# A change to a kernel

A Trainium2 kernel in raw Bass. Each change is traced through the code before it is run; then its result is given, and at the end why.

## The inputs

The reference program's inputs, by name, type and shape:

~~~text
x: float32 [16, 64, 256]
ctx_768: float32 [16, 1024, 192]
L0_xattn_Wq: float32 [256, 256]
L0_xattn_bq: float32 [256]
L0_xattn_Wk: float32 [256, 192]
L0_xattn_bk: float32 [256]
L0_xattn_Wv: float32 [256, 192]
L0_xattn_bv: float32 [256]
L0_attn_w_qkv: float32 [256, 768]
L0_attn_ln_w: float32 [256]
L0_attn_w_proj: float32 [256, 256]
L0_ffn_gate_w: float32 [8, 256]
L0_ffn_w1: float32 [8, 256, 704]
L0_ffn_w2: float32 [8, 704, 256]
L0_ffn_w3: float32 [8, 256, 704]
L0_ffn_sw1: float32 [256, 384]
L0_ffn_sw2: float32 [384, 256]
L0_ffn_sw3: float32 [256, 384]
L1_xattn_Wq: float32 [256, 256]
L1_xattn_bq: float32 [256]
L1_xattn_Wkv: float32 [512, 192]
L1_xattn_bkv: float32 [512]
L1_xattn_Wo: float32 [256, 256]
L1_xattn_bo: float32 [256]
L1_attn_attention_mask: int32 [4, 512]
L1_attn_ln_attn_g: float32 [256]
L1_attn_ln_attn_b: float32 [256]
L1_attn_Wq: float32 [256, 256]
L1_attn_bq: float32 [256]
L1_attn_Wk: float32 [256, 256]
L1_attn_bk: float32 [256]
L1_attn_Wv: float32 [256, 256]
L1_attn_bv: float32 [256]
L1_attn_ln_conv_g: float32 [256]
L1_attn_ln_conv_b: float32 [256]
L1_attn_conv_w: float32 [256, 64, 4]
L1_attn_conv_b: float32 [256]
L1_attn_ln_boom_g: float32 [256]
L1_attn_ln_boom_b: float32 [256]
L1_attn_Wb: float32 [1024, 256]
L1_attn_bb: float32 [1024]
L1_attn_Wu: float32 [256, 1024]
L1_attn_bu: float32 [256]
L1_ffn_router_W: float32 [256, 8]
L1_ffn_router_b: float32 [8]
L1_ffn_W1: float32 [8, 256, 1024]
L1_ffn_b1: float32 [8, 1024]
L1_ffn_W2: float32 [8, 1024, 256]
L1_ffn_b2: float32 [8, 256]
L2_xattn_Wq: float32 [256, 512]
L2_xattn_Wk: float32 [192, 512]
L2_xattn_Wv: float32 [192, 512]
L2_xattn_Wo: float32 [512, 256]
L2_xattn_bo: float32 [256]
L2_attn_theta_log: float32 [128]
L2_attn_nu_log: float32 [128]
L2_attn_gamma_log: float32 [128]
L2_attn_B_re: float32 [128, 256]
L2_attn_B_im: float32 [128, 256]
L2_attn_C_re: float32 [256, 128]
L2_attn_C_im: float32 [256, 128]
L2_attn_D: float32 [256]
L2_ffn_Wg: float32 [256, 8]
L2_ffn_bg: float32 [8]
L2_ffn_W1: float32 [8, 256, 1024]
L2_ffn_W2: float32 [8, 256, 1024]
L2_ffn_W3: float32 [8, 1024, 256]
L3_xattn_Wq: float32 [256, 512]
L3_xattn_Wk: float32 [192, 512]
L3_xattn_Wv: float32 [192, 512]
L3_xattn_Wo: float32 [512, 256]
L3_xattn_bo: float32 [256]
L3_attn_in_proj_w: float32 [256, 1024]
L3_attn_conv_w: float32 [512, 1, 3]
L3_attn_conv_b: float32 [512]
L3_attn_x_proj_w: float32 [512, 544]
L3_attn_dt_proj_w: float32 [512, 512]
L3_attn_dt_proj_b: float32 [512]
L3_attn_out_proj_w: float32 [512, 256]
L3_attn_A_log: float32 [512, 16]
L3_attn_D_param: float32 [512]
L3_ffn_k0: bool [512, 1024]
L3_ffn_k1: bool [1024, 1024]
L3_ffn_k2: bool [1024, 256]
L3_ffn_s0: float32 []
L3_ffn_s1: float32 []
L3_ffn_s2: float32 []
~~~

## The kernel

This version passes the check below. Parts that the changes do not touch are left out, as marked.

~~~python
import concourse.bass as bass
from concourse import mybir
from contextlib import ExitStack
F32 = mybir.dt.float32
BF16 = mybir.dt.bfloat16
U8 = mybir.dt.uint8
I32 = mybir.dt.int32
ALU = mybir.AluOpType
ACT = mybir.ActivationFunctionType
AX = mybir.AxisListType
P = 128
B, S, D = 16, 64, 256
T = B * S
NT = T // P
DC = D // P
SK, CC = 1024, 192
C1 = CC - P
KT = SK // P
HALF = 512
# ... lines 20 to 52 left out
        self.chip, self.nc = chip, chip.nc
# ... lines 54 to 63 left out
    def sbuf(self, *shape, dtype=F32):
        self.chip.names = n = self.chip.names + 1
        return self.stack.enter_context(self.nc.sbuf_tensor(f"buf{n}", list(shape), dtype))
    def psum(self, *shape):
        self.chip.names = n = self.chip.names + 1
        return self.stack.enter_context(self.nc.psum_tensor(f"acc{n}", list(shape), F32))
    def sems(self, n):
        return [self.mine.pop() for _ in range(n)]
# ... lines 72 to 88 left out
    def __init__(self, chip, st, src, twice=False):
# ... lines 90 to 92 left out
    def tile(self, dve, j):
        n = self.n
        dve.bn_stats(self.raw[:, j, :], self.src[:, j, :]).then_inc(self.measured, 1)
        dve.wait_ge(self.measured, 2 * j + 1)
        dve.bn_aggr(n.mv[:, j, :], self.raw[:, j, :]).then_inc(self.measured, 1)
# ... lines 98 to 122 left out
        self.var, self.std, self.rstd, self.shift, self.rstd2, self.shift2 = (sb(P, NT) for _ in range(6))
def idle_products(chip, pe, acc, n):
    for _ in range(n):
# ... lines 126 to 128 left out
def normed_jobs(chip, src, keep, dst, ident, jobs, loads=(), gain=None, twice=False, sets=(), setup=None, early=None,
                at=None, then=None, nbanks=4, also=None, stats=None, own=None):
    nc = chip.nc
    n = chip.norm
    rstd, shift = (n.rstd2, n.shift2) if twice else (n.rstd, n.shift)
    with Stage(chip) as st:
        turned = [[st.psum(P, HALF) for h in range(2)] for c in range(DC)]
# ... lines 136 to 139 left out
        early, then, at = early or {}, then or {}, at or {}
        statistics = Statistics(chip, st, stats) if stats is not None else None
        work = own(st, turned, banks, dve_copied, act_copied, act_steps, statistics) if own is not None else {}
        turn, counts = [], {"act": 0, "dve": 0}
        for _, _, _, on, _ in jobs:
# ... lines 145 to 250 left out
def matmul_jobs(chip, jobs, loads, setup=None, nbanks=6, then=None, stats=None, twice=False, ahead=(), also=None, first=None):
# ... lines 252 to 257 left out
        turn, counts = [], {"act": 0, "dve": 0}
        for _, _, on, _ in jobs:
# ... lines 260 to 337 left out
def halves(h):
    return slice(h * HALF, (h + 1) * HALF)
# ... lines 340 to 344 left out
        self.chip = chip
# ... lines 346 to 354 left out
        chip, par = self.chip, self.par
# ... lines 356 to 359 left out
        act.activation(self.size, self.rate, ACT.Exp, scale=-1.0).then_inc(chip.lam_ready, 1)
# ... lines 361 to 366 left out
        for part in (6.28125, 0.0019350051879882812, 3.0199e-07):
# ... lines 368 to 405 left out
        sb = buffers(chip, es)
# ... lines 407 to 410 left out
        part, drive = [sb(P, HALF) for _ in range(4)], [sb(P, HALF) for _ in range(2)]
# ... lines 412 to 483 left out
    views, at = [], 0
# ... lines 485 to 497 left out
    def sb(*shape, dtype=F32):
        chip.names = n = chip.names + 1
        return es.enter_context(chip.nc.sbuf_tensor(f"buf{n}", list(shape), dtype))
    return sb
def tile(j):
    return slice(j * P, (j + 1) * P)
# ... lines 504 to 510 left out
        sb = buffers(chip, es)
# ... lines 512 to 563 left out
        sb = buffers(chip, es)
# ... lines 565 to 687 left out
        normed_jobs(chip, H, xn, aT, ident, [], gain=gains[:, 1], stats=H, own=pooled)
# ... lines 689 to 695 left out
        normed_jobs(chip, H, xn, aT, ident, jobs, gain=gains[:, 2])
# ... lines 697 to 704 left out
        matmul_jobs(chip, jobs, [], stats=X, ahead=ahead)
# ... lines 706 to 717 left out
        def write(eng, acc, j=j):
# ... lines 719 to 722 left out
    normed_jobs(chip, X, xn, xnT, ident, jobs, loads=loads, then={"dve": lambda dve, done: chip.wait_far(dve)})
class Choice:
# ... lines 725 to 728 left out
        self.both = self.all_by_expert[:, :, :].rearrange("p e j -> p j e")
        self.hit, self.rest, self.ex, self.place = (sb(P, NT, E) for _ in range(4))
        self.part, self.top, self.best = sb(P, K, NT, E), sb(P, NT), sb(P, NT)
# ... lines 732 to 774 left out
    def exponent(self, act):
        return act.activation(self.ex[:, :, :], self.rest[:, :, :], ACT.Exp)
    def weigh(self, c, dve, scale, over_all):
        K = self.K
# ... lines 779 to 795 left out
def routed_experts(chip, X, xn, xnT, ident, logits, K, tables, width, gated, loads_of, ahead, shared=None):
    nc = chip.nc
    bias = not gated
# ... lines 799 to 801 left out
    RING = 4
    with ExitStack() as es:
        sb = buffers(chip, es)
# ... lines 805 to 810 left out
        row, scale = sb(P, K, NT), sb(P, K, NT)
# ... lines 812 to 1111 left out
        sb = buffers(chip, es)
# ... lines 1113 to 1133 left out
        sb = buffers(chip, es)
# ... lines 1135 to 1147 left out
def capacity_experts(chip, X, xn, xnT, ident, w, front, ahead):
# ... lines 1149 to 1151 left out
    CAP = int(T / E * 1.25)
    HC = CAP // 2
    SLOTS = E * CAP
    K = 2
    RING = 4
    with ExitStack() as es:
        sb = buffers(chip, es)
# ... lines 1159 to 1164 left out
        row, scale = sb(P, K, NT), sb(P, K, NT)
# ... lines 1166 to 1171 left out
        def place(c, dve, slot):
            c.link(dve.scalar_tensor_tensor(out=spill[:, :, :], in0=slot, scalar=CAP - 0.5,
                                            in1=firsts[:, E:2 * E].unsqueeze(1).broadcast_to(full),
                                            op0=ALU.is_gt, op1=ALU.mult))
            c.link(dve.tensor_tensor(choice.place[:, :, :], slot, spill[:, :, :], ALU.add))
            c.link(dve.tensor_tensor(choice.place[:, :, :], choice.place[:, :, :],
                                     firsts[:, 0:E].unsqueeze(1).broadcast_to(full), ALU.add))
            choice.rows(c, dve, row)
# ... lines 1180 to 1386 left out
    Wq, bq = front_views(chip, (DC, D), (DC,))
    return (Wq, bq), [(Wq[:, :, :], w["Wq"]), (bq, w["bq"])]
def one_head_xattn(chip, X, xn, xnT, ident, w, front, ahead):
    nc = chip.nc
    PAIRS, RING = NT, 4
    Wq, bq = front
    with ExitStack() as es:
        sb = buffers(chip, es)
        ctx = [[sb(P, KT, CC) for _ in range(2)] for _ in range(RING)]
        ct0, ct1 = [[sb(P, SK) for _ in range(2)] for _ in range(RING)], [[sb(P, HALF) for _ in range(2)] for _ in range(RING)]
        qT, q0, q1 = sb(P, DC, T), sb(P, T), sb(P, T)
        Wk, bk, of_bias = sb(P, DC, 2 * P), sb(P, DC), sb(P, PAIRS)
# ... lines 1399 to 1425 left out
        normed_jobs(chip, X, xn, xnT, ident, jobs, also=load_pairs(1), loads=chip.phases.loads,
                    then={"dve": lambda dve, done: chip.wait_far(dve)})
# ... lines 1428 to 1435 left out
        matmul_jobs(chip, jobs, [], first=chip.phases.exponents,
                    then={"pool": lambda pool, done: chip.phases.angle(pool)}, also=load_pairs(2))
# ... lines 1438 to 1485 left out
                def turn(p):
                    pe.wait_ge(exp_done, p + 1)
                    if p:
                        pe.wait_ge(turned_copied, p)
                    for k in range(KT):
                        ins = pe.transpose(acc_t[:, k, :], probs[p % 2][:, tile(k)], ident[:, :])
                    ins.then_inc(turned, 1)
                def output(p):
                    pe.wait_ge(mixed_copied, p + 1)
                    if p == 0:
                        pe.wait_ge(ones_ready, 1)
                    if p:
                        pe.wait_ge(added, p)
                    pe.matmul(acc_y[:, 0:D], m0[:, :], out0[:, :], start=True, stop=False)
                    pe.matmul(acc_y[:, 0:D], m1[:, :], out1[:, :], start=False, stop=True).then_inc(y_filled, 1)
# ... lines 1501 to 1530 left out
                def exponent(p):
                    act.wait_ge(shift_ready, p + 1)
                    if p >= 2:
                        act.wait_ge(turned, p - 1)
                    act.activation(probs[p % 2][:, :], acc_s[p % 2][:, :], ACT.Exp, bias=shift[:, p:p + 1],
                                   accum_out=total[:, p:p + 1]).then_inc(exp_done, 1)
# ... lines 1537 to 1550 left out
                def largest(p):
                    v = slice(p, p + 1)
                    dve.wait_ge(scored, p + 1)
                    dve.tensor_reduce(negmax[:, v], acc_s[p % 2][:, :], AX.X, ALU.max, negate=True).then_inc(max_ready, 1)
                    dve.wait_ge(max_ready, p + 1)
                    dve.scalar_tensor_tensor(out=shift[:, v], in0=negmax[:, v], scalar=of_bias[:, v], in1=of_bias[:, v],
                                             op0=ALU.subtract, op1=ALU.add).then_inc(shift_ready, 1)
                def keep(p):
                    dve.wait_ge(turned, p + 1)
                    if p >= 2:
                        dve.wait_ge(mixed_filled, p - 1)
                    dve.tensor_copy(probsT[p % 2][:, :, :], acc_t[:, :, :]).then_inc(turned_copied, 1)
# ... lines 1563 to 1570 left out
                def add(p):
                    dve.wait_ge(y_filled, p + 1)
                    dve.tensor_tensor(X[:, p, :], X[:, p, :], acc_y[:, 0:D], ALU.add).then_inc(added, 1)
                    dve.wait_ge(added, p + 1)
                    statistics.tile(dve, p)
# ... lines 1576 to 1625 left out
def attend_eight(chip, X, q0, q1, Wv0, Wv1, Wo, bias, w, ident, ahead):
    nc = chip.nc
    HEADS = 8
    PAIRS = B * 2
    with Stage(chip) as st:
        ctx = [st.sbuf(P, KT, CC) for _ in range(2)]
        ct0, ct1 = [st.sbuf(P, SK) for _ in range(2)], [st.sbuf(P, HALF) for _ in range(2)]
        probs = [st.sbuf(P, SK) for _ in range(4)]
        probsT = [st.sbuf(P, KT, 2 * P) for _ in range(2)]
        m0, m1 = [st.sbuf(P, HEADS, P) for _ in range(2)], [st.sbuf(P, HEADS // 2, P) for _ in range(2)]
        values = st.sbuf(P, HEADS // 2, P)
        negmax, total, inverse = st.sbuf(P, 4), st.sbuf(P, 4), st.sbuf(P, 4)
        acc_s = [st.psum(P, SK) for _ in range(2)]
        acc_t = st.psum(P, KT, P)
        acc_m = st.psum(P, HALF)
        acc_v = st.psum(P, HEADS // 2, P)
        acc_y = acc_v[:, 0:2, :].rearrange("p i t -> p (i t)")
        keys_in, ctx_in = st.sems(2), st.sems(2)
# ... lines 1644 to 1668 left out
        def _(pe):
            def scores(p):
# ... lines 1671 to 1680 left out
                for y in range(2):
                    r = p % 2 * 2 + y
                    for h in range(2):
                        at = slice(h * C1, h * C1 + C1)
# ... lines 1685 to 1687 left out
            def turn(u):
                pe.wait_ge(normed, u + 1)
                if u:
                    pe.wait_ge(turned_copied, u)
                for k in range(KT):
                    ins = pe.transpose(acc_t[:, k, :], probs[u % 4][:, tile(k)], ident[:, :])
                ins.then_inc(turned, 1)
# ... lines 1695 to 1724 left out
            def project_out(g):
                pe.wait_ge(values_ready, g + 1)
                for i in range(HEADS // 2):
                    ins = pe.matmul(acc_y, values[:, i, :], Wo[:, i, :], start=(i == 0), stop=(i == HEADS // 2 - 1))
                ins.then_inc(y_filled, 1)
# ... lines 1730 to 1746 left out
        def _(act):
            def exponent(u):
                act.wait_ge(max_ready, u + 1)
                if u >= 4:
                    act.wait_ge(turned, u - 3)
                act.activation(probs[u % 4][:, :], acc_s[u % 2][:, :], ACT.Exp, bias=negmax[:, u % 4:u % 4 + 1],
                               accum_out=total[:, u % 4:u % 4 + 1]).then_inc(exp_done, 1)
            def keep(p):
                g, e, at = p // 4, p % 2, p // 2 % 2 * S
# ... lines 1756 to 1762 left out
            def keep_values(g):
                act.wait_ge(values_filled, g + 1)
                act.copy(values[:, :, :], acc_v[:, :, :]).then_inc(values_ready, 1)
# ... lines 1766 to 1775 left out
        def _(dve):
            def largest(u):
                dve.wait_ge(scored, u + 1)
                dve.tensor_reduce(negmax[:, u % 4:u % 4 + 1], acc_s[u % 2][:, :], AX.X, ALU.max, negate=True
                                  ).then_inc(max_ready, 1)
            def normalise(u):
                v = slice(u % 4, u % 4 + 1)
                dve.wait_ge(exp_done, u + 1)
                dve.reciprocal(inverse[:, v], total[:, v]).then_inc(inverse_ready, 1)
                dve.wait_ge(inverse_ready, u + 1)
                dve.tensor_scalar(probs[u % 4][:, :], probs[u % 4][:, :], inverse[:, v], None, ALU.mult
                                  ).then_inc(normed, 1)
            def keep(u):
                p, x = u // 2, u % 2
                dve.wait_ge(turned, u + 1)
                if p >= 2:
                    dve.wait_ge(mixed, p - 1)
                dve.tensor_copy(probsT[p % 2][:, :, tile(x)], acc_t[:, :, :]).then_inc(turned_copied, 1)
            def add(g):
                if g == 0:
                    dve.wait_ge(biased, 1)
                dve.wait_ge(y_filled, g + 1)
                dve.tensor_tensor(X[:, g, :], X[:, g, :], acc_y, ALU.add).then_inc(added, 1)
                dve.wait_ge(added, g + 1)
                statistics.tile(dve, g)
# ... lines 1801 to 1815 left out
    (Wq,) = front_views(chip, (DC, 8 * S))
    return Wq, [(Wq[:, :, :], w["Wq"])]
def eight_head_xattn(chip, X, xn, xnT, ident, w, Wq, ahead):
    HEADS, DH = 8, 64
    INNER = HEADS * DH
    MC = INNER // P
    with ExitStack() as es:
        sb = buffers(chip, es)
        q0, q1 = sb(P, B, HEADS, S), sb(P, B, HEADS, S)
        Wv0, Wv1, Wo, bias = sb(P, MC, P), sb(P, MC, P), sb(P, MC, D), sb(P, D)
        with ExitStack() as inner:
# ... lines 1827 to 1829 left out
            for h in range(2):
                for m in range(MC):
                    def write(eng, acc, m=m, h=h):
                        dst = qT[:, m, halves(h)]
# ... lines 1834 to 1843 left out
            for i in range(MC):
                for t, qd in enumerate((q0, q1)):
                    for h in range(2):
                        for e in range(2):
                            at = slice(e * DH, e * DH + DH)
                            def write(eng, acc, qd=qd, n=2 * i + e, h=h):
                                dst = qd[:, 8 * h:8 * h + 8, n, :]
                                src = acc.rearrange("p (b s) -> p b s", s=S)
                                return eng.copy(dst, src) if is_scalar_engine(eng) else eng.tensor_copy(dst, src)
                            jobs.append(([(WkT[at, i, tile(t)], qT[at, i, halves(h)])], (P, HALF),
                                         ("act", "dve")[e], write))
# ... lines 1855 to 1875 stand in the diff
        jobs = []
        for h in range(2):
# ... lines 1878 to 1885 stand in the diff
                            ins = eng.tensor_scalar(dst, src, bq[:, m:m + 1], side[:, t:t + 1], ALU.add, ALU.mult)
                    return ins
                jobs.append((h, [(Wq[:, k, tile(m)], xnT[:, k, halves(h)]) for k in range(DC)], (P, HALF),
                             ("dve", "act")[m], write))
        normed_jobs(chip, X, xn, xnT, ident, jobs,
                    loads=[(Wk0[:, :], w["Wk"][0:P]), (Wkv1[0:C1, :], w["Wk"][P:CC]),
                           (Wv0[:, :], w["Wv"][0:P]), (Wkv1[C1:P, :], w["Wv"][P:CC]), (Wo[:, :, :], w["Wo"]),
                           (bias[:, :], w["bo"].partition_broadcast(P)), (own[:, :], w["own_channels"]),
                           (bk[:, :], w["bk"]), (bv[:, :], w["bv"])], setup=shifts,
                    then={"dve": lambda dve, done: chip.wait_far(dve)})
        with Stage(chip) as st:
# ... lines 1897 to 1920 stand in the diff
                chip.load_far(sync, ahead)
# ... lines 1922 to 1928 stand in the diff
                chip.wait_far(sync)
            @block.gpsimd
# ... lines 1931 to 2114 stand in the diff
                    dve.wait_ge(y_filled, g + 1)
# ... lines 2116 to 2135 stand in the diff
    n = 64
    e = (1 - np.cos((np.arange(n) + 0.5) * np.pi / n)) / 2
    fit = np.polynomial.Polynomial.fit(e, np.log1p(e) / e, 9, domain=[0, 1]).convert()
    return [float(c) for c in fit.coef]
def selective_scan_front(chip, w):
    Win, cw, cb = front_views(chip, (DC, 4 * D), (4, 3), (4,))
    return (Win, cw, cb), [(Win[:, :, :], w["in_proj_w"]), (cw[:, :, :], w["conv_w"]), (cb, w["conv_b"])]
def selective_scan(chip, X, xn, xnT, ident, w, front, ahead):
    nc = chip.nc
    CH, NS = 512, 16
    C = CH // P
    with ExitStack() as es:
        sb = buffers(chip, es)
# ... lines 2149 to 2153 left out
        early = es.enter_context(ExitStack())
        Wx, Wdt = (buffers(chip, early)(P, C, n) for n in (CH + 2 * NS, CH))
        rows_dram = nc.dram_tensor("state_rows", [NS, T], F32, kind="Internal").ap()
        with ExitStack() as inner:
# ... lines 2158 to 2178 left out
            def activate(act, done):
# ... lines 2180 to 2183 left out
                act.activation(A[:, :, :], A[:, :, :], ACT.Exp).then_inc(done["act_steps"], 1)
# ... lines 2185 to 2191 left out
        with ExitStack() as inner:
            ib = buffers(chip, inner)
            low, bc = ib(P, C, T), ib(2 * NS, T)
            e, p, du = (ib(P, C, T) for _ in range(3))
            coef = log1p_coefficients()
            with Stage(chip) as st:
# ... lines 2198 to 2200 left out
                (projected, low_ready, filled, magnitude, exp_done, links, du_ready, turned, copied, rows_turned,
                 kept) = st.sems(11)
                block = st.block()
                @block.sync
                def _(sync):
                    st.clear_other_set(sync)
                    sync.wait_ge(low_ready, C + 2)
# ... lines 2208 to 2210 left out
                def _(pe):
                    def project(h):
                        for i in range(C + 1):
                            n, m = h * (C + 1) + i, (i - 1) % (C + 1)
                            r = P if m < C else 2 * NS
                            if n >= 2:
                                pe.wait_ge(low_ready, n - 1)
# ... lines 2218 to 2221 left out
                    def step(h):
                        for m in range(C):
                            n = h * C + m
                            if n >= 3:
                                pe.wait_ge(exp_done, n - 2)
                            for k in range(C):
                                if m == 0:
                                    pe.wait_ge(low_ready, h * (C + 1) + k + 2)
# ... lines 2230 to 2232 left out
                    def turn(q):
# ... lines 2234 to 2302 left out
        ROUNDS, UNITS = C // 2 * NS, C * NS
        with Stage(chip) as st:
# ... lines 2305 to 2307 left out
            acc_d, acc_y = ([st.psum(P, T) for _ in range(2)] for _ in range(2))
            rows_in = st.sems(2)
            cleared, diag_ready, exp_done, driven, scanned, out_ready, summed, kept = st.sems(8)
# ... lines 2311 to 2411 left out
        matmul_jobs(chip, jobs, [], stats=X, ahead=ahead)
# ... lines 2413 to 2415 left out
def local_attention(chip, X, xn, xnT, ident, w, W, ahead):
    nc = chip.nc
    DH = 16
    GROUPS = NT
    with ExitStack() as es:
        sb = buffers(chip, es)
        a, kT, v = sb(P, B, DC, 2, 2, S), sb(P, DC, T), sb(P, B, 8, 2 * DH)
        Wp, side, lnw, mask = sb(P, 4, D), sb(P, DC, 4), sb(P, DC), sb(P, 4)
# ... lines 2424 to 2512 left out
        with Stage(chip) as st:
# ... lines 2514 to 2545 left out
            def _(pe):
# ... lines 2547 to 2588 left out
                def output(g):
                    pe.wait_ge(mixed_copied, g + 1)
                    if g:
                        pe.wait_ge(added, g)
                    for i in range(4):
                        ins = pe.matmul(acc_y[:, 0:D], mT[g % 2][:, i, :], Wp[:, i, :], start=(i == 0), stop=(i == 3))
                    ins.then_inc(y_filled, 1)
# ... lines 2596 to 2608 left out
            def _(act):
                def exponent(g):
                    act.wait_ge(shifted, g + 1)
                    act.activation(blocks(probs[g % 3]), blocks(probs[g % 3]), ACT.Exp).then_inc(exp_done, 1)
                def keep(g, x):
                    act.wait_ge(turned, 2 * g + x + 1)
                    if g >= 2 and x == 0:
                        act.wait_ge(mixed, g - 1)
                    act.copy(probsT[g % 2][:, x, :, :], acc_t[:, :, :]).then_inc(turned_copied, 1)
# ... lines 2618 to 2636 left out
            def _(dve):
                def shift(g):
# ... lines 2639 to 2655 left out
                def add(g):
                    dve.wait_ge(y_filled, g + 1)
                    dve.tensor_tensor(X[:, g, :], X[:, g, :], acc_y[:, 0:D], ALU.add).then_inc(added, 1)
                    dve.wait_ge(added, g + 1)
                    statistics.tile(dve, g)
# ... lines 2661 to 2668 left out
def program(nc, w, out, stages):
    chip = Chip(nc)
    with ExitStack() as es:
        X = es.enter_context(nc.sbuf_tensor("x_tokens", [P, NT, D], F32))
        xn = es.enter_context(nc.sbuf_tensor("xn_tokens", [P, NT, D], F32))
        xnT = es.enter_context(nc.sbuf_tensor("xn_features", [P, DC, T], F32))
        ident = es.enter_context(nc.sbuf_tensor("identity", [P, P], F32))
        zeros = chip.zeros = es.enter_context(nc.sbuf_tensor("zeros", [P, D], F32))
        chip.sent_rows = nc.dram_tensor("rows_sent", [TILES * P, D], F32, kind="Internal").ap()
        chip.done_rows = nc.dram_tensor("rows_done", [TILES * P, D], F32, kind="Internal").ap()
        slots = E * int(T / E * 1.25)
        chip.slots_sent = nc.dram_tensor("slots_sent", [slots + E * T, D], F32, kind="Internal").ap()
        chip.slots_done = nc.dram_tensor("slots_done", [slots + 1, D], F32, kind="Internal").ap()
        chip.slots_early = nc.dram_tensor("slots_early", [slots - slots // E + 1, D], F32, kind="Internal").ap()
        chip.sent, chip.done = (r.rearrange("(n p) d -> n p d", p=P) for r in (chip.sent_rows, chip.done_rows))
        chip.norm = Norm(buffers(chip, es))
        chip.phases = Phases(chip, buffers(chip, es), w)
        chip.front = es.enter_context(nc.sbuf_tensor("first_weights", [P, FRONT], F32))
        def sub(prefix):
            own = {k[len(prefix):]: v for k, v in w.items() if k.startswith(prefix)}
            return {**own, "ctx": w["ctx"], "ctxT": w["ctxT"], "x": w["x"], "identity": w["identity"]}
        fronts = [FRONTS[s](chip, sub(s + "_")) for s in stages] + [((), [])]
        chip.first_loads = fronts[0][1]
        chip.ident = ident
# ... lines 2693 to 2706 left out
def layouts(inputs):
# ... lines 2708 to 2763 left out
        o[p + "Wo"] = kpn(a[p + "Wo"].reshape(8, 64, D)[by_block].reshape(-1, D))
    p = "L1_xattn_"
    H1, DH = 16, 16
    o[p + "Wq"], o[p + "bq"] = kpn(a[p + "Wq"].T), cols(a[p + "bq"])
    wkv, bkv = a[p + "Wkv"].reshape(H1, 2, DH, CC), a[p + "bkv"].reshape(H1, 2, DH)
# ... lines 2769 to 2775 stand in the diff
    q = "L0_attn_"
    wqkv = a[q + "w_qkv"]
    wv = wqkv[:, 2 * D:].reshape(D, 2, 2, 2, 2, 16).transpose(0, 3, 1, 2, 4, 5).reshape(D, D)
    o[q + "w_qkv"] = kpn(np.concatenate([wqkv[:, :2 * D], wv], axis=1))
    wp = np.zeros((2, 2, 32, 2, 2, D), np.float32)
# ... lines 2781 to 2787 stand in the diff
    p = "L3_attn_"
    for n in ("in_proj_w", "x_proj_w", "dt_proj_w", "out_proj_w"):
        o[p + n] = kpn(a[p + n])
    for n in ("conv_b", "dt_proj_b", "D_param"):
# ... lines 2792 to 2801 left out
    whole = a[p + "w2"].shape[1] // P * P
# ... lines 2803 to 2838 left out
~~~

## The check

Each version is built for the chip and then run in the instruction-level simulator with its race detector on. The run must end, and the outputs must be finite and agree with the reference within bounds. A version can fail by a data race, a semaphore race, a deadlock, NaN or inf, wrong values, a read of memory that it has not written, or a refusal by the build. The simulator fills memory that was never written with NaN and refuses most reads of bytes that still belong to an earlier tile. The race detector takes semaphore waits and drains, with what follows from them, as order. Queue order serves between TensorE's matmuls and transposes, except in the row-tile case below; on another engine it does not order a compute instruction's write after an earlier compute instruction's read, whatever the distance. It also counts as data races, when nothing orders them, two engines on one PSUM bank and 32-partition quadrant, reads included; two matmuls from different row tiles of one tiling mode into one bank and quadrant; and two Pool instructions in which different Q7 cores both read or both write the same 16 partitions, the cores being counted from each operand's start partition. A wait on an engine's compute instruction covers its earlier compute instructions. Most reads of SBUF or PSUM bytes last written under another tensor's name are refused, padding included.

## Change 1, to the kernel above

~~~diff
--- before.py
+++ after.py
@@ -1855,21 +1855,23 @@
             matmul_jobs(chip, jobs, [])
         attend_eight(chip, X, q0, q1, Wv0, Wv1, Wo, bias, w, ident, ahead)
 def sixteen_head_xattn_front(chip, w):
-    Wq, bq, side = front_views(chip, (DC, D), (DC,), (4,))
+    Wq, bq, side = front_views(chip, (DC, D), (DC,), (2,))
     return (Wq, bq, side), [(Wq[:, :, :], w["Wq"]), (bq, w["bq"]), (side, w["side"])]
 def sixteen_head_xattn(chip, X, xn, xnT, ident, w, front, ahead):
     nc = chip.nc
     HEADS, DH = 16, 16
-    DUOS, QUADS, ROUNDS = B * 4, B * 2, B // 2
-    JOBS = 8
-    RING = 8
+    QUADS, STEPS = B * 2, B * 4
+    PER_BATCH = 4
+    MORE = STEPS - PER_BATCH
+    UNITS = 4
+    HT = KT // 2
     with ExitStack() as es:
         sb = buffers(chip, es)
-        a = sb(P, B, DC, 2, 2, S)
+        a = sb(P, B, DC, 2, S)
         Wq, bq, side = front
         Wk0, Wv0, Wkv1 = sb(P, D), sb(P, D), sb(P, D)
         Wo, bias, bk, bv = sb(P, DC, D), sb(P, D), sb(P, DC), sb(P, DC)
-        own, shift = sb(P, 2 * DH), sb(P, DC, 4)
+        own, shift = sb(P, 2 * DH), sb(P, DC, 2)
         def shifts(dve, chain):
             for m in range(DC):
                 chain.link(dve.tensor_scalar(shift[:, m, :], side[:, :], bq[:, m:m + 1], None, ALU.mult))
@@ -1878,8 +1880,8 @@
             for m in range(DC):
                 def write(eng, acc, m=m, h=h):
                     src = acc.rearrange("p (b s) -> p b s", s=S)
-                    for t in range(4):
-                        dst = a[:, 8 * h:8 * h + 8, m, t // 2, t % 2, :]
+                    for t in range(2):
+                        dst = a[:, 8 * h:8 * h + 8, m, t, :]
                         if is_scalar_engine(eng):
                             ins = eng.activation(dst, src, ACT.Identity, bias=shift[:, m, t:t + 1], scale=side[:, t:t + 1])
                         else:
@@ -1897,24 +1899,30 @@
             ct0, ct1 = ([st.sbuf(P, SK) for _ in range(2)] for _ in range(2))
             kT = [st.sbuf(P, DC, SK) for _ in range(2)]
             v = [st.sbuf(P, KT, D) for _ in range(3)]
-            probs = [st.sbuf(P, SK) for _ in range(4)]
-            probsT = st.sbuf(P, RING, KT, P)
-            total, inverse = st.sbuf(P, RING), st.sbuf(P, 4)
-            negmax = st.sbuf(P, 4)
-            spread, scale, scaled = st.sbuf(P, P), st.sbuf(P, P), st.sbuf(P, P)
+            probs = [st.sbuf(P, UNITS, HALF) for _ in range(2)]
+            probsT = st.sbuf(P, 2, UNITS, HT, P)
+            negmax, total = st.sbuf(P, 2, 2, UNITS), st.sbuf(P, 2, 2, UNITS)
+            low, gap, factor, part = st.sbuf(P, UNITS), st.sbuf(P, 2, UNITS), st.sbuf(P, 2, UNITS), st.sbuf(P, 2, UNITS)
+            whole, inverse, weight = st.sbuf(P, UNITS), st.sbuf(P, UNITS), st.sbuf(P, 2, UNITS)
+            spread, scale, scaled, both = st.sbuf(P, 2, P), st.sbuf(P, 2 * P), st.sbuf(P, 2 * P), st.sbuf(P, P)
             mT = [st.sbuf(P, DC, P) for _ in range(2)]
-            acc_s = [st.psum(P, SK) for _ in range(2)]
-            acc_t = st.psum(P, KT, P)
-            acc_kv = st.psum(P, HALF)
+            acc_s = [st.psum(P, HALF) for _ in range(UNITS)]
+            acc_t = [st.psum(P, HT, P) for _ in range(2)]
+            acc_k = st.psum(P, HALF)
             acc_oy = st.psum(P, HALF)
-            acc_o, acc_scale, acc_y = acc_oy[:, 0:P], acc_oy[:, P:2 * P], acc_oy[:, 2 * P:4 * P]
+            acc_o, acc_scale, acc_y = acc_oy[:, 0:2 * P], acc_oy[:, 2 * P:4 * P], acc_oy[:, 2 * P:4 * P]
             ctx_in = st.sems(2)
-            (scored, max_ready, exp_done, turned, turned_copied, mixed, inverse_ready, spread_ready,
-             scale_ready, scaled_ready, mixed_ready, y_filled, added, kv_filled, kv_ready, biased) = st.sems(16)
+            (scored, max_ready, exp_done, turned, copied_by_dve, copied_by_act, mixed, low_ready, gap_ready, factor_ready,
+             part_ready, whole_ready, inverse_ready, weight_ready, spread_ready, spread_turned, scale_ready, scaled_ready,
+             both_ready, mixed_ready, y_filled, added, kv_filled, kv_ready, biased) = st.sems(25)
             statistics = Statistics(chip, st, X, twice=True)
             block = st.block()
-            def place(u):
-                return 2 * (1 - u % 2) + u // 2 % 2
+            first_banks = [acc_k[:, :], acc_t[0].rearrange("p k r -> p (k r)"), acc_t[1].rearrange("p k r -> p (k r)"),
+                           acc_oy[:, :]]
+            def bank(n):
+                if n < 2 * PER_BATCH:
+                    return first_banks[n % 4]
+                return acc_k[:, :] if n % 2 else acc_s[0][:, :]
             @block.sync
             def _(sync):
                 st.clear_other_set(sync)
@@ -1922,7 +1930,7 @@
                 for b in range(B):
                     x = b % 2
                     if b >= 2:
-                        sync.wait_ge(kv_filled, JOBS * b - JOBS)
+                        sync.wait_ge(kv_filled, 2 * PER_BATCH * (b - 1))
                     sync.dma_start(ct0[x][:, :], w["ctxT"][b, 0:P]).then_inc(ctx_in[x], 16)
                     for g in range(2):
                         sync.dma_start(ct1[x][g * C1:g * C1 + C1, :], w["ctxT"][b, P:CC]).then_inc(ctx_in[x], 16)
@@ -1931,184 +1939,204 @@
             def _(pool):
                 pool.tensor_tensor(X[:, :, :], X[:, :, :], bias[:, :].unsqueeze(1).broadcast_to([P, NT, D]), ALU.add
                                    ).then_inc(biased, 1)
+                def per_half(t):
+                    return t[:, :].unsqueeze(1).broadcast_to([P, 2, UNITS])
                 for q in range(QUADS):
+                    x = q % 2
+                    pool.wait_ge(low_ready, q + 1)
+                    pool.tensor_tensor(gap[:, :, :], per_half(low), negmax[:, x, :, :], ALU.subtract).then_inc(gap_ready, 1)
+                    pool.wait_ge(factor_ready, q + 1)
+                    pool.tensor_tensor(part[:, :, :], factor[:, :, :], total[:, x, :, :], ALU.mult).then_inc(part_ready, 1)
+                    pool.wait_ge(part_ready, q + 1)
+                    pool.tensor_tensor(whole[:, :], part[:, 0, :], part[:, 1, :], ALU.add).then_inc(whole_ready, 1)
                     pool.wait_ge(inverse_ready, q + 1)
+                    pool.tensor_tensor(weight[:, :, :], factor[:, :, :], per_half(inverse), ALU.mult).then_inc(weight_ready, 1)
+                    pool.wait_ge(weight_ready, q + 1)
                     if q:
-                        pool.wait_ge(mixed, q)
-                    pool.tensor_tensor(spread[:, :].rearrange("p (r d) -> p r d", r=4),
-                                       inverse[:, :].unsqueeze(2).broadcast_to([P, 4, 2 * DH]),
-                                       own[:, :].unsqueeze(1).broadcast_to([P, 4, 2 * DH]), ALU.mult
+                        pool.wait_ge(spread_turned, q)
+                    pool.tensor_tensor(spread[:, :, :].rearrange("p h (i d) -> p (h i) d", i=UNITS),
+                                       weight[:, :, :].rearrange("p h i -> p (h i)").unsqueeze(2)
+                                       .broadcast_to([P, 2 * UNITS, 2 * DH]),
+                                       own[:, :].unsqueeze(1).broadcast_to([P, 2 * UNITS, 2 * DH]), ALU.mult
                                        ).then_inc(spread_ready, 1)
-            early = [acc_kv[:, :], acc_t[:, 0:4, :].rearrange("p k r -> p (k r)"),
-                     acc_t[:, 4:8, :].rearrange("p k r -> p (k r)")]
-            def bank(n):
-                return early[n % 3] if n < JOBS else acc_kv[:, :]
             @block.tensor
             def _(pe):
                 def bank_free(n):
-                    if n >= JOBS:
-                        pe.wait_ge(kv_ready, n)
-                    elif n >= 3:
-                        pe.wait_ge(kv_ready, n - 2)
-                def keys_wide(n, start):
-                    i, x = n % JOBS // 2, n // JOBS % 2
-                    return pe.matmul(bank(n), Wk0[:, tile(i // 2)], ct0[x][:, halves(i % 2)], start=start, stop=not start)
-                def keys_rest(n, start):
-                    i, x = n % JOBS // 2, n // JOBS % 2
-                    return pe.matmul(bank(n), Wkv1[0:C1, tile(i // 2)], ct1[x][0:C1, halves(i % 2)], start=start,
-                                     stop=not start)
-                def values_rest(n):
-                    i, x = n % JOBS // 2, n // JOBS % 2
-                    for s in range(2):
-                        pe.matmul(bank(n)[:, s * D:(s + 1) * D], ct1[x][C1:P, tile(2 * i + s)], Wkv1[C1:P, :],
-                                  start=(s == 0), stop=False)
-                def values_wide(n):
-                    i, x = n % JOBS // 2, n // JOBS % 2
-                    for s in range(2):
-                        ins = pe.matmul(bank(n)[:, s * D:(s + 1) * D], ct0[x][:, tile(2 * i + s)], Wv0[:, :],
-                                        start=False, stop=(s == 1))
+                    if n >= 2 * PER_BATCH:
+                        if n % 2:
+                            pe.wait_ge(kv_ready, n - 1)
+                        else:
+                            pe.wait_ge(exp_done, UNITS * (n // 2 - PER_BATCH) + 1)
+                    elif n >= 4:
+                        pe.wait_ge(kv_ready, n - 3)
+                def project(n):
+                    j, x = n // 2 % PER_BATCH, n // 2 // PER_BATCH % 2
+                    values, keys = bank(n), bank(n + 1)
+                    if j == 0:
+                        pe.wait_ge(ctx_in[x], 48 * (n // 2 // PER_BATCH // 2) + 48)
+                    bank_free(n)
+                    bank_free(n + 1)
+                    pe.matmul(keys, Wkv1[0:C1, tile(j // 2)], ct1[x][0:C1, halves(j % 2)], start=True, stop=False)
+                    for t in range(2):
+                        pe.matmul(values[:, t * D:(t + 1) * D], ct1[x][C1:P, tile(2 * j + t)], Wkv1[C1:P, :],
+                                  start=(t == 0), stop=False)
+                    for t in range(2):
+                        ins = pe.matmul(values[:, t * D:(t + 1) * D], ct0[x][:, tile(2 * j + t)], Wv0[:, :],
+                                        start=False, stop=(t == 1))
                     ins.then_inc(kv_filled, 1)
-                def open_keys(n):
-                    if n % JOBS == 0:
-                        pe.wait_ge(ctx_in[n // JOBS % 2], 48 * (n // JOBS // 2) + 48)
-                    bank_free(n)
-                    keys_wide(n, True)
-                def scores(d):
-                    b, c, sub = d // 4, d % 4 // 2, d % 2
-                    n = JOBS + 2 * d
-                    more = d < DUOS - 4
-                    def score(g, h):
-                        at = slice(g * C1, g * C1 + C1)
-                        return pe.matmul(acc_s[1 - g][:, halves(h)], a[at, b, c, sub, :, :],
-                                         kT[b % 2][at, c, halves(h)], start=True, stop=True)
-                    if d % 4 == 0:
-                        pe.wait_ge(kv_ready, JOBS * b + JOBS - 1)
-                    if more:
-                        keys_rest(n, False).then_inc(kv_filled, 1)
-                    if d:
-                        pe.wait_ge(exp_done, 2 * d)
-                    score(1, 0)
-                    score(0, 0)
-                    score(1, 1).then_inc(scored, 1)
-                    score(0, 1).then_inc(scored, 1)
-                    if more:
-                        bank_free(n + 1)
-                        values_rest(n + 1)
-                def turn(u):
-                    pe.wait_ge(exp_done, u + 1)
-                    if u:
-                        pe.wait_ge(turned_copied, u)
-                    for k in range(KT):
-                        ins = pe.transpose(acc_t[:, k, :], probs[u % 4][:, tile(k)], ident[:, :])
+                    pe.matmul(keys, Wk0[:, tile(j // 2)], ct0[x][:, halves(j % 2)], start=False, stop=True
+                              ).then_inc(kv_filled, 1)
+                def scores(s):
+                    b, c, h = s // 4, s % 4 // 2, s % 2
+                    pe.wait_ge(kv_ready, 2 * s + 2)
+                    if 1 <= s <= MORE:
+                        pe.wait_ge(kv_ready, 2 * PER_BATCH + 2 * (s - 1) + 1)
+                    for i in range(UNITS):
+                        if s:
+                            pe.wait_ge(exp_done, UNITS * (s - 1) + i + 1)
+                    for i in range(UNITS):
+                        at = slice(32 * i, 32 * i + 32)
+                        pe.matmul(acc_s[i][:, :], a[at, b, c, :, :], kT[b % 2][at, c, halves(h)], start=True, stop=True
+                                  ).then_inc(scored, 1)
+                def turn(s, i):
+                    pe.wait_ge(exp_done, UNITS * s + i + 1)
+                    if i >= 2:
+                        pe.wait_ge(copied_by_dve, 3 * s + i - 1)
+                    elif s and i == 1:
+                        pe.wait_ge(copied_by_act, s)
+                    elif s:
+                        pe.wait_ge(copied_by_dve, 3 * s)
+                    for k in range(HT):
+                        ins = pe.transpose(acc_t[i % 2][:, k, :], probs[s % 2][:, i, tile(k)], ident[:, :])
                     ins.then_inc(turned, 1)
-                def mix(q):
-                    b, c = q // 2, q % 2
-                    if c == 0:
-                        pe.wait_ge(kv_ready, JOBS * b + JOBS)
-                    pe.wait_ge(turned_copied, 4 * q + 4)
+                def mix(s):
+                    b, c, h = s // 4, s % 4 // 2, s % 2
+                    pe.wait_ge(kv_ready, 2 * PER_BATCH * b + 4 * h + 3)
+                    pe.wait_ge(copied_by_dve, 3 * s + 3)
+                    pe.wait_ge(copied_by_act, s + 1)
+                    if s >= 2:
+                        pe.wait_ge(scaled_ready, s // 2)
+                    for k in range(HT):
+                        for i in range(UNITS):
+                            at = slice(32 * i, 32 * i + 32)
+                            c0 = c * P + 32 * i
+                            ins = pe.matmul(acc_o[at, h * P:h * P + P], v[b % 3][:, h * HT + k, c0:c0 + 32],
+                                            probsT[:, s % 2, i, k, :], start=(k == 0), stop=(k == HT - 1))
+                    ins.then_inc(mixed, 1)
+                def turn_spread(q):
+                    pe.wait_ge(spread_ready, q + 1)
                     if q:
-                        pe.wait_ge(mixed_ready, q)
-                    if q and q % 4 == 0:
+                        pe.wait_ge(scale_ready, q)
+                    if q >= 4 and q % 4 == 0:
                         pe.wait_ge(added, q // 4)
-                    for k in range(KT):
-                        for i in range(4):
-                            u = 4 * q + i
-                            t = place(u)
-                            c0 = c * P + t * 2 * DH
-                            pe.matmul(acc_o[t * 2 * DH:(t + 1) * 2 * DH, :], v[b % 3][:, k, c0:c0 + 2 * DH],
-                                      probsT[:, u % RING, k, :], start=(k == 0), stop=(k == KT - 1))
-                    pe.wait_ge(spread_ready, q + 1)
-                    pe.matmul(acc_scale, spread[:, :], ident[:, :], start=True, stop=True).then_inc(mixed, 1)
+                    for h in range(2):
+                        ins = pe.transpose(acc_scale[:, h * P:h * P + P], spread[:, h, :], ident[:, :])
+                    ins.then_inc(spread_turned, 1)
                 def output(g):
                     pe.wait_ge(mixed_ready, 4 * g + 4)
                     for c in range(DC):
                         ins = pe.matmul(acc_y, mT[g % 2][:, c, :], Wo[:, c, :], start=(c == 0), stop=(c == DC - 1))
                     ins.then_inc(y_filled, 1)
-                for n in range(0, JOBS, 2):
-                    open_keys(n)
-                    bank_free(n + 1)
-                    keys_rest(n, False).then_inc(kv_filled, 1)
-                    values_rest(n + 1)
-                    values_wide(n + 1)
-                open_keys(JOBS)
-                for d in range(DUOS + 3):
-                    if d < DUOS:
-                        scores(d)
-                    if d < DUOS - 4:
-                        values_wide(JOBS + 2 * d + 1)
-                    if 1 <= d <= DUOS:
-                        turn(2 * d - 2)
-                    if d >= 3 and d % 2 == 1:
-                        mix((d - 3) // 2)
-                    if d >= 10 and d % 8 == 2:
-                        output((d - 10) // 8)
-                    if d + 1 < DUOS - 4:
-                        open_keys(JOBS + 2 * d + 2)
-                    if 1 <= d <= DUOS:
-                        turn(2 * d - 1)
+                for n in range(0, 2 * PER_BATCH, 2):
+                    project(n)
+                for s in range(STEPS + 3):
+                    if s < STEPS:
+                        scores(s)
+                    if 1 <= s <= STEPS:
+                        turn(s - 1, 0)
+                        turn(s - 1, 1)
+                    if s >= 10 and s % 8 == 2:
+                        output((s - 10) // 8)
+                    if 2 <= s < STEPS + 2:
+                        mix(s - 2)
+                    if s >= 3 and s % 2 == 1:
+                        turn_spread((s - 3) // 2)
+                    if s < MORE:
+                        project(2 * PER_BATCH + 2 * s)
+                    if 1 <= s <= STEPS:
+                        turn(s - 1, 2)
+                        turn(s - 1, 3)
                 idle_products(chip, pe, acc_s[0], 6)
             @block.scalar
             def _(act):
                 def project_out(n):
-                    x, i, acc = n // JOBS % 2, n % JOBS // 2, bank(n)
+                    b, j = n // 2 // PER_BATCH, n // 2 % PER_BATCH
                     act.wait_ge(kv_filled, n + 1)
-                    if n % 2 == 0:
-                        if i == 0 and n >= 2 * JOBS:
-                            act.wait_ge(scored, (n // JOBS - 1) * 8)
-                        act.activation(kT[x][:, i // 2, halves(i % 2)], acc, ACT.Identity, bias=bk[:, i // 2:i // 2 + 1]
-                                       ).then_inc(kv_ready, 1)
+                    if n % 2:
+                        if j == 0 and b >= 2:
+                            act.wait_ge(scored, UNITS * PER_BATCH * (b - 1))
+                        act.activation(kT[b % 2][:, j // 2, halves(j % 2)], bank(n), ACT.Identity,
+                                       bias=bk[:, j // 2:j // 2 + 1]).then_inc(kv_ready, 1)
                     else:
-                        if i == 0 and n >= 3 * JOBS:
-                            act.wait_ge(mixed, (n // JOBS - 2) * 2)
-                        act.copy(v[n // JOBS % 3][:, 2 * i:2 * i + 2, :], acc.rearrange("p (k d) -> p k d", k=2)).then_inc(kv_ready, 1)
-                def exponent(u):
-                    act.wait_ge(max_ready, u + 1)
-                    if u >= 4:
-                        act.wait_ge(turned, u - 3)
-                    if u >= RING and u % 4 == 0:
-                        act.wait_ge(inverse_ready, (u - RING) // 4 + 1)
-                    sum_at = u // 4 % 2 * 4 + place(u)
-                    act.activation(probs[u % 4][:, :], acc_s[u % 2][:, :], ACT.Exp, bias=negmax[:, u % 4:u % 4 + 1],
-                                   accum_out=total[:, sum_at:sum_at + 1]).then_inc(exp_done, 1)
-                for n in range(JOBS):
+                        if j == 0 and b >= 3:
+                            act.wait_ge(mixed, PER_BATCH * (b - 2))
+                        act.copy(v[b % 3][:, 2 * j:2 * j + 2, :], bank(n).rearrange("p (k d) -> p k d", k=2)
+                                 ).then_inc(kv_ready, 1)
+                def exponent(s, i):
+                    x, h = s // 2 % 2, s % 2
+                    act.wait_ge(max_ready, UNITS * s + i + 1)
+                    if s >= 2:
+                        act.wait_ge(turned, UNITS * (s - 2) + i + 1)
+                    act.activation(probs[s % 2][:, i, :], acc_s[i][:, :], ACT.Exp, bias=negmax[:, x, h, i:i + 1],
+                                   accum_out=total[:, x, h, i:i + 1]).then_inc(exp_done, 1)
+                def factors(q):
+                    act.wait_ge(gap_ready, q + 1)
+                    if q:
+                        act.wait_ge(weight_ready, q)
+                    act.activation(factor[:, :, :], gap[:, :, :], ACT.Exp).then_inc(factor_ready, 1)
+                def keep_last(s):
+                    act.wait_ge(turned, UNITS * s + 4)
+                    if s >= 2:
+                        act.wait_ge(mixed, s - 1)
+                    act.copy(probsT[:, s % 2, 3, :, :], acc_t[1][:, :, :]).then_inc(copied_by_act, 1)
+                for n in range(2 * PER_BATCH):
                     project_out(n)
-                for d in range(DUOS):
-                    if d < DUOS - 4:
-                        project_out(JOBS + 2 * d)
-                    exponent(2 * d)
-                    if d < DUOS - 4:
-                        project_out(JOBS + 2 * d + 1)
-                    exponent(2 * d + 1)
+                for s in range(STEPS + 1):
+                    if s < STEPS:
+                        for i in range(UNITS):
+                            exponent(s, i)
+                        if s % 2:
+                            factors(s // 2)
+                    if s < MORE:
+                        project_out(2 * PER_BATCH + 2 * s)
+                        project_out(2 * PER_BATCH + 2 * s + 1)
+                    if s:
+                        keep_last(s - 1)
                 statistics.root(act)
             @block.vector
             def _(dve):
-                def largest(u):
-                    dve.wait_ge(scored, u + 1)
-                    dve.tensor_reduce(negmax[:, u % 4:u % 4 + 1], acc_s[u % 2][:, :], AX.X, ALU.max, negate=True
+                def largest(s, i):
+                    dve.wait_ge(scored, UNITS * s + i + 1)
+                    dve.tensor_reduce(negmax[:, s // 2 % 2, s % 2, i:i + 1], acc_s[i][:, :], AX.X, ALU.max, negate=True
                                       ).then_inc(max_ready, 1)
-                def keep(u):
-                    dve.wait_ge(turned, u + 1)
-                    if u >= RING and u % 4 == 0:
-                        dve.wait_ge(mixed, (u - RING) // 4 + 1)
-                    dve.tensor_copy(probsT[:, u % RING, :, :], acc_t[:, :, :]).then_inc(turned_copied, 1)
+                def lowest(q):
+                    x = q % 2
+                    dve.wait_ge(max_ready, 2 * UNITS * (q + 1))
+                    if q:
+                        dve.wait_ge(gap_ready, q)
+                    dve.tensor_tensor(low[:, :], negmax[:, x, 0, :], negmax[:, x, 1, :], ALU.min).then_inc(low_ready, 1)
+                def keep(s, i):
+                    dve.wait_ge(turned, UNITS * s + i + 1)
+                    if s >= 2:
+                        dve.wait_ge(mixed, s - 1)
+                    dve.tensor_copy(probsT[:, s % 2, i, :, :], acc_t[i % 2][:, :, :]).then_inc(copied_by_dve, 1)
                 def invert(q):
-                    c = 4 * q % RING
-                    dve.wait_ge(exp_done, 4 * q + 4)
-                    if q:
-                        dve.wait_ge(spread_ready, q)
-                    dve.reciprocal(inverse[:, :], total[:, c:c + 4]).then_inc(inverse_ready, 1)
+                    dve.wait_ge(whole_ready, q + 1)
+                    dve.reciprocal(inverse[:, :], whole[:, :]).then_inc(inverse_ready, 1)
                 def finish(q):
                     b, c = q // 2, q % 2
                     g, at = b // 2, b % 2 * S
-                    dve.wait_ge(mixed, q + 1)
+                    dve.wait_ge(spread_turned, q + 1)
                     dve.tensor_copy(scale[:, :], acc_scale).then_inc(scale_ready, 1)
                     dve.wait_ge(scale_ready, q + 1)
                     dve.tensor_tensor(scaled[:, :], acc_o, scale[:, :], ALU.mult).then_inc(scaled_ready, 1)
                     dve.wait_ge(scaled_ready, q + 1)
+                    dve.tensor_tensor(both[:, :], scaled[:, 0:P], scaled[:, P:2 * P], ALU.add).then_inc(both_ready, 1)
+                    dve.wait_ge(both_ready, q + 1)
                     if g >= 2 and q % 4 == 0:
                         dve.wait_ge(y_filled, g - 1)
-                    dve.scalar_tensor_tensor(out=mT[g % 2][:, c, at:at + S], in0=scaled[:, 0:S], scalar=bv[:, c:c + 1],
-                                             in1=scaled[:, S:2 * S], op0=ALU.add, op1=ALU.add).then_inc(mixed_ready, 1)
+                    dve.scalar_tensor_tensor(out=mT[g % 2][:, c, at:at + S], in0=both[:, 0:S], scalar=bv[:, c:c + 1],
+                                             in1=both[:, S:2 * S], op0=ALU.add, op1=ALU.add).then_inc(mixed_ready, 1)
                 def add(g):
                     if g == 0:
                         dve.wait_ge(biased, 1)
@@ -2116,20 +2144,23 @@
                     dve.tensor_tensor(X[:, g, :], X[:, g, :], acc_y, ALU.add).then_inc(added, 1)
                     dve.wait_ge(added, g + 1)
                     statistics.tile(dve, g)
-                for d in range(DUOS + 3):
-                    if d < DUOS:
-                        largest(2 * d)
-                        largest(2 * d + 1)
-                    if 1 <= d <= DUOS:
-                        keep(2 * d - 2)
-                    if d >= 3 and d % 2 == 1:
-                        finish((d - 3) // 2)
-                    if d >= 10 and d % 8 == 2:
-                        add((d - 10) // 8)
-                    if 1 <= d <= DUOS:
-                        keep(2 * d - 1)
-                    if d >= 2 and d % 2 == 0 and (d - 2) // 2 < QUADS:
-                        invert((d - 2) // 2)
+                for s in range(STEPS + 3):
+                    if s < STEPS:
+                        for i in range(UNITS):
+                            largest(s, i)
+                        if s % 2:
+                            lowest(s // 2)
+                    if 1 <= s <= STEPS:
+                        keep(s - 1, 0)
+                        keep(s - 1, 1)
+                    if s >= 3 and s % 2 == 1:
+                        finish((s - 3) // 2)
+                    if s >= 2 and s % 2 == 0 and s // 2 <= QUADS:
+                        invert(s // 2 - 1)
+                    if s >= 10 and s % 8 == 2:
+                        add((s - 10) // 8)
+                    if 1 <= s <= STEPS:
+                        keep(s - 1, 2)
                 statistics.close(dve)
 def log1p_coefficients():
     import numpy as np
@@ -2769,7 +2800,7 @@
     for n, x in enumerate("kv"):
         o[p + "W" + x], o[p + "b" + x] = wkv[:, n].reshape(D, CC).T, cols(bkv[:, n].reshape(D))
     o[p + "Wo"], o[p + "bo"] = kpn(a[p + "Wo"].T), a[p + "bo"]
-    side = np.arange(P)[:, None] // DH % 4 == np.arange(4)[None]
+    side = np.arange(P)[:, None] // DH % 2 == np.arange(2)[None]
     o[p + "side"] = (side * DH ** -0.5).astype(np.float32)
     own = (np.arange(P)[:, None] // S == np.arange(2)[None]).astype(np.float32)
     o[p + "own_channels"] = np.repeat(own, DH, axis=1)
@@ -2781,7 +2812,8 @@
     wp[:, :, :16] = a[q + "w_proj"].reshape(2, 2, 2, 2, 16, D).transpose(1, 3, 4, 2, 0, 5)
     o[q + "w_proj"] = wp.reshape(P, 4, D)
     o[q + "ln_w"] = cols(a[q + "ln_w"])
-    o[q + "side"] = o[p + "side"]
+    side = np.arange(P)[:, None] // DH % 4 == np.arange(4)[None]
+    o[q + "side"] = (side * DH ** -0.5).astype(np.float32)
     o[q + "twice"] = np.tile(np.eye(S, dtype=np.float32), (2, 2))
     later = np.where(np.arange(S)[None] <= np.arange(P)[:, None] % S, 0.0, -1e30).astype(np.float32)
     o[q + "causal"] = np.tile(later[:, None], (1, 8, 1))
~~~

### Trace

1. The hunks in order.
- Front: `side` narrows from 4 columns to 2. `a` becomes [P,B,DC,2,S] and `shift` becomes (P,DC,2).
- `write`: two masked copies of q instead of four.
- Stage buffers: `probs` 2×[P,4,512], `probsT` [P,2,4,4,P], split statistics, four score banks, two `acc_t`, `acc_k`, `acc_oy`, 25 semaphores, and a new `bank(n)`.
- Sync: the context reload waits `kv_filled` at `2 * PER_BATCH * (b - 1)`.
- Pool: a chain of gap, part, whole, weight and spread.
- PE: `project`, `scores`, `turn`, `mix`, `turn_spread`, `output`, and the loop.
- ACT: `project_out`, `exponent`, `factors`, `keep_last`.
- DVE: `largest`, `lowest`, `keep`, `invert`, `finish`, and the loop.
- Layouts: `side` gets period 2, and the L0 copy keeps period 4.

2. Do shapes and PSUM space fit? `acc_s` takes four banks (512 fp32 each), `acc_t` two (4×128 = 512 each), `acc_k` one and `acc_oy` one: eight in all. A quadrant of 32 partitions holds two heads of 16, and `side` masks by `// DH % 2`, so `a[at, b, c, :, :]` gives 2×64 = 128 columns, as M requires. L0 rebuilds its four-column `side`. `probs` shrinks from 4×4 KiB to 2×8 KiB, the same total, and `probsT` from 32 KiB to 16 KiB. The semaphore pool's size is in left-out lines.

3. Row tiles. `scores` issues K=32 products from row tiles 0, 32, 64 and 96 into `acc_s[0..3]`, each in its own bank. In `project`, the keys' K=64 product at row 0 and the values' at row 64 go to different banks; the K=128 products that follow are another mode. `mix` uses four column tiles, each in its own quadrant. No conflict among PE writes.

4. Bank reuse in the projections. n=4..7 wait `kv_ready` n-3, so bank n-4 has been read. n=8 uses `acc_s[0]` after `exp_done >= 1`; `exponent(0,0)` itself waited for `max_ready`, so DVE's read is also over. n=9 waits `kv_ready >= 8`, which covers `acc_k` at n=4. `scores(1)` waits `kv_ready >= 9`, so the n=8 value is out of `acc_s[0]`, and every first bank (`acc_t`, `acc_oy`) is free before `turn(0,0)` and `mix(0)`. Middle, s=30: n=68 waits `exp_done >= 121`, which is exponent(30,0). Last, s=59: n=126 waits 237, and `scores(60)` waits 127. These hold.

5. Are keys and values ready and not overwritten? Step s=4b+j needs key job 8b+2j+1, so the count is 2s+2, as written. `mix` with half h needs value job 8b+4h+2, so 8b+4h+3, as written. `kT` reuse waits `scored` 16(b-1), the end of batch b-2. `v` reuse waits `mixed` 4(b-2), the end of batch b-3. Both match.

6. Turned probabilities. `acc_t[0]` serves i=0 and 2, `acc_t[1]` serves 1 and 3. turn(s,2) waits dve 3s+1, turn(s,3) 3s+2, turn(s+1,0) 3s+3, and turn(s+1,1) waits act s+1. Each is the reader of that bank's previous contents. `keep` and `keep_last` at s≥2 wait `mixed` s-1, so mix(s-2) has read the slot.

7. Can the Pool chain stall or overwrite? q=0 passes with `invert(0)` at DVE s=2. q=1: `spread` waits `spread_turned >= 1`, from PE s=3, before ACT's `factors(2)` at s=5 needs gap(2). Weight(q) overwrites what spread(q-1) reads. Its wait on `inverse_ready` q+1 follows DVE's `finish(q-1)`, which waited for `spread_turned` q, which needs that spread: ordered. `part` and `whole` are covered by the `inverse_ready` waits; `factor` by `weight_ready`; `total` and `negmax` by `factors` and `lowest` one quad later. All Pool operands start at partition 0, so cores keep their own partitions.

8. DVE's own reuse. `both` is rewritten after `scaled_ready` q+1, an instruction later than the previous `mT` write that read it; a wait on it covers the earlier one. `scale` is covered by the former `scaled_ready` wait.

9. Now `acc_oy`, which holds `acc_o` (columns 0:256) and `acc_y`/`acc_scale` (256:512) in one bank. The removed `mix` had `if q and q % 4 == 0: pe.wait_ge(added, q // 4)`. In the new code that wait stands only in `turn_spread`. Is `mix` after `output` ordered against `add`?
PE at s=10: scores(10), turn(9,0), turn(9,1), output(0) with `y_filled` 1, then mix(8). Waits of mix(8): `kv_ready >= 19`; `copied_by_dve >= 27`; `copied_by_act >= 9`; `scaled_ready >= 4`.
DVE: the 27th copy is keep(8,2), issued in its iteration s=9. `scaled_ready` 4 is finish(3), also s=9. `add(0)` comes in iteration s=10, after largest(10,·), keep(9,0), keep(9,1) and invert(4). So neither count implies `add(0)`.
ACT: `copied_by_act` 9 is keep_last(8), in iteration s=9; it waits `turned >= 36` and `mixed >= 7`. Nothing there depends on `added`. `kv_ready >= 19` is older work as well.

10. Could an earlier PE wait at s=10 imply it? scores(10) waits exp_done 40 and kv_ready 27; turn(9,0) waits dve 27; turn(9,1) waits act 9; output(0) waits `mixed_ready >= 4`. None is after `add(0)`, which itself needs `y_filled` from output(0). The first wait on `added` is turn_spread(4) at s=11, `added >= 1`, after mix(8) and mix(9).
Hence mix(8) writes `acc_o[at, 0:128]` in all four quadrants while DVE's `X[:, g, :] + acc_y` reads columns 256:512 of the same bank with no order between them. The bytes are disjoint, yet the Trainium skill's PSUM page states that TensorE and VectorE on one bank and quadrant collide whatever the columns. The check counts that as a data race. The same occurs at s=18 with mix(16) and add(1), and so on up to add(6). For add(7), at s=66, no mix follows.

11. Other accesses to `acc_oy`: mix(2q+2) waits `scaled_ready` q+1, after finish(q)'s two reads. output(g) waits `mixed_ready` 4g+4. turn_spread(q) follows mix(2q+1) and `scale_ready` q. Accumulation: a `start=True` in a later group clears bits only for finished groups, so data stays right. Values are therefore not the first concern.

12. Is there a deadlock before that? DVE finish(q) at s=2q+3 needs turn_spread(q) at PE s=2q+3, which precedes that iteration's `project` and needs only keep(2q+1,2), keep_last(2q+1) and spread(q), all from earlier iterations. turn(s-1,2) needs keep(s-1,0), issued on DVE before finish. No cycle appears.

13. Weighing: the forecast is a bank race between PE's mix(8) and DVE's add(0) on `acc_oy`. No wait orders them on any schedule, and no other fault was met earlier.

Verdict before the run: it fails with a data race (chance of passing: 4 in 100).

### Result

The version failed with a data race.

~~~text
PsumBankConflict: PSUM bank conflict (core 0): DVE READ(acc255) and the earlier PE WRITE(acc255) both use PSUM bank 7, partitions 0-31, and nothing orders them: the earlier instruction is PE instruction #2112 and engine DVE is only synchronized with PE instructions through #2103.
Prior Instruction I-4887 :  PE Matmult out=[dt.float32@acc255_set:[[512, 32], [1, 128]]] in=[dt.float32@buf232_set+256:[[4096, 128], [1, 128]], dt.float32@buf229_set+512:[[2048, 128], [1, 32]]] start_tensor_calc=False stop_tensor_calc=False tile_size=(128, 32) tile_position=(0, 0) 
Current Instruction I-9951 : DVE TensorTensor wait:S[stage_0_9]>=1 out=[dt.float32@x_tokens_set:[[2048, 128], [1, 256]]] in=[dt.float32@x_tokens_set:[[2048, 128], [1, 256]], dt.float32@acc255_set+256:[[512, 128], [1, 256]]] op=AluOpType.add  update:S[stage_0_8]++1
~~~

## Trying a fix

Steps 9 and 10 found this fault. PE #2112 is a product of mix(8) (offsets 256 and 512: k=2, i=0), in acc255, `acc_oy`. DVE's wait of at least 1 covers #2103, the end of output(0). One repair is to hold each `mix` after `output` until `add`.

~~~diff
--- before.py
+++ after.py
@@ -2017,4 +2017,6 @@
                     if s >= 2:
                         pe.wait_ge(scaled_ready, s // 2)
+                    if s >= 8 and s % 8 == 0:
+                        pe.wait_ge(added, s // 8)
                     for k in range(HT):
                         for i in range(UNITS):
~~~

mix(8) through mix(56) now wait for add(0) through add(6); no mix follows add(7). The new risk is a deadlock. At s=10, `add(0)` needs scores(10), turn(9,0), turn(9,1), output(0) and the Pool chain for q=4, all independent of mix(8); keep(9,·) needs only mix(7). Later rounds repeat this. Buffers and counts are unchanged, so the remaining risk is a second fault hidden behind the first, perhaps in left-out lines or the later rounds. Chance of passing: 90 in 100.

The patched version passed the check.

The pass confirms that holding `mix(8)` to `mix(56)` for `add(0)` to `add(6)` closes the fault without a deadlock in the simulator; the patched version was not run on a chip. "keep(9,·) needs only mix(7)" is true of the `mixed` waits alone: each `keep` also waits on `turned`, and for `keep(9,2)` that comes from `turn(9,2)`, which PE issues after `mix(8)`; DVE issues `keep(9,2)` after `add(0)`, so no cycle follows. The patch cures the fault and gives up the overlap of those mixes with `add`. The `added` wait left in `turn_spread` is redundant.

## Why change 1 failed

TensorE and VectorE may not be on one PSUM bank and quadrant at once, whatever the columns: the check and the Trainium skill's PSUM page both forbid it. Before the change, the first `mix` after each `output` carried `pe.wait_ge(added, q // 4)`.

On a chip an overlap would raise `PSUM_COLLISION` and could corrupt the read, by the PSUM page; not run.

The trace in hindsight. The forecast was right, by the real cause. Steps 9 and 10 decided it: the four waits of `mix(8)` (19, 27, 9, 4) and the first `added` wait at s=11 all recount correctly.

One step overstates. Step 12 says `turn_spread` "needs only keep(2q+1,2), keep_last(2q+1) and spread(q)". It also waits `scale_ready` q for q ≥ 1 and `added` q // 4 at q = 4, 8 and so on, and the mix before it waits `scaled_ready` q for q ≥ 1. All of these come from earlier iterations, so no cycle follows.

Step 2 left the semaphore pool to unprinted lines; that this version built and ran to the conflict settles it. The pass of the patched version supports the closed checks on values and deadlock in the simulator, not on a chip.

To carry over. When a reordered PE loop puts a new matmul behind the one that fills a PSUM bank, list the waits of that matmul and of the PE instructions before it, and check that one of them follows the other engine's read of the same bank and quadrant, or that this read waits for the new matmul, even if the columns are disjoint. A guard left on a later writer does not cover it.
